# A change to a kernel

A Trainium2 kernel in raw Bass. Each change is traced through the code before it is run; then its result is given, and at the end why.

## The inputs

From the reference program:

~~~python
kernel_name = 'mk_dlrm_tower_d1_rec_r8_c2f529'
~~~

The reference program's inputs, by name, type and shape:

~~~text
dense_ctx: float32 [512, 16]
ids: int32 [512, 39]
tbl_0: float32 [12500, 32]
tbl_1: float32 [12500, 32]
tbl_2: float32 [12500, 32]
tbl_3: float32 [1000, 32]
tbl_4: float32 [1250, 32]
tbl_5: float32 [1000, 32]
tbl_6: float32 [125000, 32]
tbl_7: float32 [1000, 32]
tbl_8: float32 [12500, 32]
tbl_9: float32 [12500, 32]
tbl_10: float32 [125000, 32]
tbl_11: float32 [1000, 32]
tbl_12: float32 [125000, 32]
tbl_13: float32 [12500, 32]
tbl_14: float32 [125000, 32]
tbl_15: float32 [12500, 32]
tbl_16: float32 [12500, 32]
tbl_17: float32 [125000, 32]
tbl_18: float32 [1250, 32]
tbl_19: float32 [1250, 32]
tbl_20: float32 [12500, 32]
tbl_21: float32 [125000, 32]
tbl_22: float32 [1000, 32]
tbl_23: float32 [1000, 32]
tbl_24: float32 [1250, 32]
tbl_25: float32 [1250, 32]
tbl_26: float32 [12500, 32]
tbl_27: float32 [1250, 32]
tbl_28: float32 [1000, 32]
tbl_29: float32 [1250, 32]
tbl_30: float32 [1250, 32]
tbl_31: float32 [1000, 32]
tbl_32: float32 [12500, 32]
tbl_33: float32 [12500, 32]
tbl_34: float32 [12500, 32]
tbl_35: float32 [1000, 32]
tbl_36: float32 [1250, 32]
tbl_37: float32 [1000, 32]
tbl_38: float32 [12500, 32]
W_top1: float32 [416, 512]
b_top1: float32 [512]
W_top2: float32 [512, 256]
b_top2: float32 [256]
W_top3: float32 [256, 1]
L0_rec_W0: float32 [1521, 200]
L0_rec_W1: float32 [3900, 200]
L0_rec_W2: float32 [3900, 200]
L0_rec_b0: float32 [200]
L0_rec_b1: float32 [200]
L0_rec_b2: float32 [200]
~~~

## The kernel

This version passes the check below. Lines that stand in the diff are not repeated here, as marked.

~~~python
from contextlib import ExitStack
import concourse.bass as bass
from concourse import mybir
F32 = mybir.dt.float32
F32R = mybir.dt.float32r
I32 = mybir.dt.int32
U32 = mybir.dt.uint32
ALU = mybir.AluOpType
ACT = mybir.ActivationFunctionType
AX = mybir.AxisListType
BATCH, FIELDS, DIM = 512, 39, 32
HIDDEN, MIX = 100, 200
CONTEXT, TOP1, TOP2 = 16, 512, 256
P = 128
GROUPS, FIELD_TILES = 5, 8
LANES, HIDDEN_TILES = 25, 4
ROWS = GROUPS * LANES
CHUNK_BATCH = 8
CHUNK = CHUNK_BATCH * DIM
CHUNKS = BATCH // CHUNK_BATCH
BLOCKS = CHUNK // P
GATHERS = 3
GATHER = FIELDS * CHUNK_BATCH // GATHERS
assert GATHER * GATHERS == FIELDS * CHUNK_BATCH and GATHER <= P
UNIT = 4
UNITS_OF_LAYER = [FIELD_TILES // UNIT, FIELD_TILES * HIDDEN_TILES // UNIT, FIELD_TILES * HIDDEN_TILES // UNIT]
UNITS_PER_STEP = sum(UNITS_OF_LAYER)
PASSES_PER_STEP = 3
WHOLE = {1: 3}
# ... lines 30 to 36 stand in the diff
NUMBER = {p: n for n, p in enumerate(ORDER)}
IS_WHOLE = [WHOLE.get(layer) == n for layer, _ in ORDER for n in range(UNITS_OF_LAYER[layer])]
FIRST_UNIT = {p: sum(UNITS_OF_LAYER[q[0]] for q in ORDER[:n]) for n, p in enumerate(ORDER)}
LOOP_FIRST = 3
class Pass:
    def __init__(self, layer, chunk, like=None):
        self.layer, self.chunk = layer, chunk
# ... lines 44 to 50 stand in the diff
            return NUMBER[layer, self.chunk - back]
        return self.chunk * PASSES_PER_STEP + (NUMBER[layer, self.like - back] - self.like * PASSES_PER_STEP)
    def unit(self, n=0):
        first = FIRST_UNIT[self.layer, self.like] + n
        return first if self.fixed else self.chunk * UNITS_PER_STEP + (first - self.like * UNITS_PER_STEP)
    def whole(self, n):
        return WHOLE.get(self.layer) == n
    def split(self, n, fixed=False):
        first = IS_WHOLE[:FIRST_UNIT[self.layer, self.like] + n].count(False)
        return first if self.fixed or fixed else self.chunk * SPLIT_PER_STEP + (first - self.like * SPLIT_PER_STEP)
    def slot(self, n):
        return self.split(n, fixed=True) % SLOTS
    def before_in_slot(self, n):
        unit = FIRST_UNIT[self.layer, self.like] + n
        same = [u for u in range(unit) if IS_WHOLE[u] == self.whole(n)]
        places = 1 if self.whole(n) else SLOTS
# ... lines 67 to 96 stand in the diff
            like = LOOP_FIRST + s
            run(Segment(step_passes(c + s, like), step_passes(c + s - 1, like - 1), Pass(1, c + s + 1, like + 1)))
    last = CHUNKS - 1
    run(Segment([Pass(1, last), Pass(2, last - 1), Pass(2, last)], step_passes(last - 1, last - 1)))
def pair_runs():
    runs = []
    for g in range(GROUPS):
        for lane in range(3 * FIELD_TILES):
            field = FIELD_TILES * ((g + lane // FIELD_TILES) % GROUPS) + lane % FIELD_TILES
            p = g * LANES + lane
            if field >= FIELDS:
                continue
            if runs and runs[-1][0] + runs[-1][2] == p and runs[-1][1] + runs[-1][2] == field:
                runs[-1][2] += 1
            else:
# ... lines 112 to 132 stand in the diff
        def sb(stack, name, shape, dt=F32):
            return stack.enter_context(nc.sbuf_tensor(name, shape, dt))
        def sem(name):
            return whole.enter_context(nc.semaphore(name))
        x_rows = nc.dram_tensor("x_rows", (CHUNKS, FIELDS, CHUNK), F32, kind="Internal").ap()
        w = [sb(whole, f"w{layer}_split", [P, (UNITS_OF_LAYER[layer] - (layer in WHOLE)) * UNIT, 2, MIX], F32R)
             for layer in range(3)]
        w_whole = sb(whole, "w_whole", [P, len(WHOLE), UNIT, MIX])
        mixed = sb(whole, "mixed", [P, 4, BATCH])
        sums = sb(whole, "sums", [P, 4, CHUNK_BATCH])
        hidden_bias = sb(whole, "hidden_bias", [P, 2, HIDDEN_TILES])
        direct_bias = sb(whole, "direct_bias", [P, 4])
        top1_bias = sb(whole, "top1_bias", [P, TOP1 // P])
        top2_bias = sb(whole, "top2_bias", [P, TOP2 // P])
        ident = sb(whole, "ident", [P, P])
        all_ids = sb(whole, "all_ids", [P, CHUNKS, GATHERS], I32)
        first_rows = sb(whole, "first_rows", [P, GATHERS], I32)
        rows_now = sb(whole, "rows_now", [P, GATHERS], I32)
        gathered = sb(whole, "gathered", [P, GATHERS, DIM])
        with ExitStack() as main:
            fields = [None] * SLOTS
            fields[1] = sb(main, "fields1", [P, FIELD_TILES, CHUNK])
            hidden1 = sb(main, "hidden1", [P, HIDDEN_TILES, CHUNK])
            fields[0] = sb(main, "fields0", [P, FIELD_TILES, CHUNK])
            pair = sb(main, "pair", [P, CHUNK])
            z = [sb(main, f"z{n}", [P, UNIT, CHUNK]) for n in range(SLOTS)]
            z_hi = [sb(main, f"z_hi{n}", [P, UNIT, CHUNK], F32R) for n in range(SLOTS)]
            z_lo = [sb(main, f"z_lo{n}", [P, UNIT, CHUNK], F32R) for n in range(SLOTS)]
            z_whole = sb(main, "z_whole", [P, UNIT, CHUNK])
            cross = sb(main, "cross", [P, BLOCKS, MIX])
            total = sb(main, "total", [P, BLOCKS, MIX])
# ... lines 164 to 170 stand in the diff
        top1 = sb(closing, "top1", [P, 4, TOP1])
        top1_context = sb(closing, "top1_context", [P, TOP1])
        context = sb(closing, "context", [P, BATCH])
        top2 = sb(closing, "top2", [P, TOP1 // P, TOP2])
        top3 = sb(closing, "top3", [P, TOP2 // P])
        t1 = sb(closing, "t1", [P, TOP1 // P, BATCH])
        t2 = sb(closing, "t2", [P, TOP2 // P, BATCH])
# ... lines 178 to 184 stand in the diff
        w_lo_made = sem("w_lo_made")
        small_loaded = sem("small_loaded")
        ids_loaded = sem("ids_loaded")
        padding_zero = sem("padding_zero")
        rows_made = sem("rows_made")
        rows_gathered = sem("rows_gathered")
        rows_stored = sem("rows_stored")
        fields_loaded = sem("fields_loaded")
        pair_loaded = sem("pair_loaded")
        products_made = sem("products_made")
        hi_made = sem("hi_made")
        lo_made = sem("lo_made")
        units_mixed = sem("units_mixed")
        cross_copied = sem("cross_copied")
        totals_made = sem("totals_made")
        totals_spread = sem("totals_spread")
        passes_turned = sem("passes_turned")
# ... lines 202 to 208 stand in the diff
        waits_passed = {"sp": sem("sp_waits_passed"), "pool": sem("pool_waits_passed")}
        block = whole.enter_context(nc.Block())
        def wait_alone(engine, name, semaphore, count):
            engine.wait_ge(semaphore, count)
# ... lines 213 to 222 stand in the diff
                wait_alone(sp, "sp", rows_stored, c * 16 + 16)
                for g in range(GROUPS):
                    n = min(FIELD_TILES, FIELDS - FIELD_TILES * g)
                    rows = x_rows[bass.ds(c, 1), FIELD_TILES * g:FIELD_TILES * g + n, :]
                    sp.dma_start(fields[like % SLOTS][LANES * g:LANES * (g + 1), 0:n, :],
                                 rows.to_broadcast([LANES, n, CHUNK])).then_inc(fields_loaded, 16)
                for p, f, n in PAIR_RUNS:
                    sp.dma_start(pair[p:p + n, :],
                                 x_rows[bass.ds(c, 1), f:f + n, :].rearrange("c f s -> (c f) s")
                                 ).then_inc(pair_loaded, 16)
            def store_sums(p):
# ... lines 234 to 262 stand in the diff
                        last_user = Pass(0, 1) if p.fixed and p.chunk == 1 else Pass(2, p.chunk - 2, p.like - 2)
                        wait_alone(sp, "sp", products_made, last_user.unit(last_user.units))
# ... lines 265 to 276 stand in the diff
            sp.dma_start(out, y_row[0:1, :]).then_inc(y_stored, 16)
            sp.wait_ge(y_stored, 16)
        @block.gpsimd
        def _(pool):
            pool.wait_ge(ids_loaded, 32)
            with pool.Fori(0, CHUNKS) as c:
                pool.tensor_tensor(rows_now[0:GATHER, :],
                                   all_ids[0:GATHER, bass.ds(c, 1), :].rearrange("p c q -> p (c q)"),
                                   first_rows[0:GATHER, :], ALU.add).then_inc(rows_made, 1)
                wait_alone(pool, "pool", rows_made, c + 1)
                for q in range(GATHERS):
                    pool.indirect_dma_start(
                        out=gathered[0:GATHER, q, :], out_offset=None, in_=table,
                        in_offset=bass.IndirectOffsetOnAxis(ap=rows_now[0:GATHER, q:q + 1].bitcast(U32), axis=0),
                    ).then_inc(rows_gathered, 16)
                wait_alone(pool, "pool", rows_gathered, c * (16 * GATHERS) + 16 * GATHERS)
                pool.dma_start(x_rows[bass.ds(c, 1), :, :].rearrange("c f (b d) -> (c f b) d", d=DIM)
                               .rearrange("(q p) d -> p q d", p=GATHER),
                               gathered[0:GATHER]).then_inc(rows_stored, 16)
                wait_alone(pool, "pool", rows_stored, c * 16 + 16)
        @block.scalar
        def _(act):
            act.dma_start(all_ids[0:GATHER], ids).then_inc(ids_loaded, 16)
# ... lines 300 to 312 stand in the diff
                if p.before_in_slot(n) is not None:
                    act.wait_ge(units_mixed, p.before_in_slot(n))
                act.activation(z_hi[p.slot(n)][0:ROWS], z[p.slot(n)][0:ROWS], ACT.Copy).then_inc(hi_made, 1)
            def copy_cross(p):
                act.wait_ge(units_mixed, p.unit(p.units))
                act.activation(cross[:], mix[p.bank][:, :, MIX:2 * MIX], ACT.Copy).then_inc(cross_copied, 1)
            def spread_total(p):
                act.wait_ge(totals_made, p.number() + 1)
                for b in range(BLOCKS):
                    lanes = total[:, b, 0:HIDDEN].rearrange("p (j l) -> p j l", j=HIDDEN_TILES).unsqueeze(2)
                    last = act.activation(spread[:, b].rearrange("p j (g l) -> p j g l", g=GROUPS),
                                          lanes.to_broadcast([P, HIDDEN_TILES, GROUPS, LANES]), ACT.Copy)
                last.then_inc(totals_spread, 1)
# ... lines 326 to 334 stand in the diff
                turned = turned_direct(p)
                for half, k in enumerate(range(rows.start, rows.stop)):
                    last = act.activation(turned[:, half], turned[:, half], ACT.Relu,
# ... lines 338 to 344 stand in the diff
                        copy_cross(ended[ADD])
                    if SPREAD in ended and ended[SPREAD].layer < 2:
# ... lines 347 to 387 stand in the diff
                    if n == 0:
                        dve.wait_ge(pair_loaded, p.chunk * (16 * len(PAIR_RUNS)) + 16 * len(PAIR_RUNS))
                        dve.wait_ge(fields_loaded, p.chunk * (16 * GROUPS) + 16 * GROUPS)
                    other = pair[0:ROWS, :]
# ... lines 392 to 398 stand in the diff
                elif not p.fixed or p.split(n) >= SLOTS:
                    dve.wait_ge(lo_made, p.split(n) + 1 - SLOTS)
                place = z_whole if p.whole(n) else z[p.slot(n)]
                dve.tensor_tensor(place[0:ROWS], fields[p.like % SLOTS][0:ROWS, i:i + UNIT, :],
                                  other.unsqueeze(1).to_broadcast([ROWS, UNIT, CHUNK]),
                                  ALU.mult).then_inc(products_made, 1)
            def make_lo(p, n):
                dve.wait_ge(hi_made, p.split(n) + 1)
                if p.before_in_slot(n) is not None:
                    dve.wait_ge(units_mixed, p.before_in_slot(n))
                dve.tensor_tensor(z_lo[p.slot(n)][0:ROWS], z[p.slot(n)][0:ROWS],
                                  z_hi[p.slot(n)][0:ROWS].bitcast(F32), ALU.subtract).then_inc(lo_made, 1)
            def add_cross(p):
                dve.wait_ge(cross_copied, p.number() + 1)
                if not p.fixed or p.number() > 0:
                    dve.wait_ge(passes_turned, p.number())
                dve.tensor_tensor(total[:], mix[p.bank][:, :, 0:MIX], cross[:], ALU.add).then_inc(totals_made, 1)
            def sum_columns(p):
                dve.wait_ge(passes_activated, p.number() + 1)
                if not p.fixed or p.chunk > 0:
                    dve.wait_ge(sums_stored[p.layer], p.chunk * 16)
                dve.tensor_reduce(sums[0:HIDDEN, direct_rows(p.layer), :],
                                  turned_direct(p).rearrange("p h (b d) -> p h b d", d=DIM),
                                  AX.X, ALU.add).then_inc(passes_summed, 1)
# ... lines 423 to 429 stand in the diff
                        add_cross(ended[ADD])
                    if SUM in ended:
# ... lines 432 to 454 stand in the diff
                        pe.wait_ge(whole_loaded, 16 * len(WHOLE))
                    for k in range(UNIT):
                        for b in range(BLOCKS):
                            mm = pe.matmul(mix[p.bank][:, b, 0:MIX], z_whole[0:ROWS, k, P * b:P * (b + 1)],
                                           w_whole[0:ROWS, list(WHOLE).index(p.layer), k, :], start=False,
# ... lines 460 to 473 stand in the diff
                mm.then_inc(units_mixed, 1)
            def hidden_passes(p):
                before = sum(q[0] < 2 for q in ORDER[:NUMBER[p.layer, p.like]])
                return before if p.fixed else p.chunk * 2 + (before - 2 * p.like)
            def turn(p):
                if p.layer < 2:
# ... lines 480 to 485 stand in the diff
                            at = CHUNK * (j % 2) + P * b
                            pe.transpose(mix[p.bank][0:ROWS, j // 2, at:at + P], spread[:, b, j, :], ident[:])
                    halves = range(2) if p.layer == 2 else (1,)
                    for h, half in enumerate(halves):
                        last = pe.transpose(turned_direct(p)[:, h, P * b:P * (b + 1)],
# ... lines 491 to 524 stand in the diff
    def given(name):
        return np.asarray(inputs[name])
    tables = [given(f"tbl_{f}") for f in range(FIELDS)]
    starts = np.cumsum([0] + [t.shape[0] for t in tables[:-1]]).astype(np.int32)
    by_row = np.repeat(starts, CHUNK_BATCH).reshape(GATHERS, GATHER)
    by_chunk = given("ids").reshape(CHUNKS, CHUNK_BATCH, FIELDS).transpose(0, 2, 1).reshape(CHUNKS, GATHERS, GATHER)
    arrays = {
        "table": np.concatenate(tables),
        "dense_t": np.ascontiguousarray(given("dense_ctx").T),
        "ids": np.ascontiguousarray(by_chunk.transpose(2, 0, 1)),
        "table_start": np.ascontiguousarray(by_row.T),
# ... lines 536 to 542 stand in the diff
        for turn in range(3):
            other = (g + turn) % GROUPS
# ... lines 545 to 560 stand in the diff
    arrays["bias_direct"] = np.ascontiguousarray(
        np.stack([biases[0][HIDDEN:], biases[1][HIDDEN:], biases[2][:HIDDEN], biases[2][HIDDEN:]], axis=1))
    arrays["w_top1"] = given("W_top1")
    arrays["b_top1"] = np.ascontiguousarray(given("b_top1").reshape(TOP1 // P, P).T)
    arrays["w_top2"] = given("W_top2")
    arrays["b_top2"] = np.ascontiguousarray(given("b_top2").reshape(TOP2 // P, P).T)
    arrays["w_top3"] = np.ascontiguousarray(given("W_top3").reshape(TOP2 // P, P).T)
    return arrays
def kernel(**inputs):
    import concourse.bacc as bacc
    from concourse.bass_utils import run_bass_kernel_spmd
    nc = bacc.Bacc("TRN2", target_bir_lowering=False, num_devices=1)
    arrays = lay_out(inputs)
    aps = {name: nc.dram_tensor(name, a.shape, mybir.dt.from_np(a.dtype), kind="ExternalInput").ap()
           for name, a in arrays.items()}
    out = nc.dram_tensor("out", (BATCH, 1), F32, kind="ExternalOutput").ap()
    tower(nc, out=out.rearrange("b one -> one b"), **aps)
    result = run_bass_kernel_spmd(nc, [arrays], core_ids=[0])
    return result.results[0]["out"]
~~~

## The check

Each version is built for the chip and then run in the instruction-level simulator with its race detector on. The run must end, and the outputs must be finite and agree with the reference within bounds. A version can fail by a data race, a semaphore race, a deadlock, NaN or inf, wrong values, a read of memory that it has not written, or a refusal by the build. The simulator fills memory that was never written with NaN and refuses most reads of bytes that still belong to an earlier tile.

## Change 1, to the kernel above

~~~diff
--- before.py
+++ after.py
@@ -30,7 +30,7 @@
 SPLIT_PER_STEP = UNITS_PER_STEP - len(WHOLE)
 SLOTS = 3
 ADD, SPREAD, TURN, ACTIVATE, SUM = SLOTS, SLOTS + 1, 3, SLOTS + 3, SLOTS + 4
-ORDER = [(0, 0), (1, 0), (0, 1)]
+ORDER = [(0, 0), (0, 1), (1, 0)]
 for _c in range(1, CHUNKS - 1):
     ORDER += [(1, _c), (0, _c + 1), (2, _c - 1)]
 ORDER += [(1, CHUNKS - 1), (2, CHUNKS - 2), (2, CHUNKS - 1)]
@@ -44,7 +44,7 @@
         self.fixed = isinstance(chunk, int)
         self.like = chunk if self.fixed else like
         self.units = UNITS_OF_LAYER[layer]
-        self.bank = 0 if self.fixed and (layer, chunk) == ORDER[-1] else layer
+        self.bank = {(0, 1): 2, ORDER[-1]: 0}.get((layer, chunk) if self.fixed else None, layer)
     def number(self, layer=None, back=0):
         layer = self.layer if layer is None else layer
         if self.fixed:
@@ -67,30 +67,35 @@
         return None if len(same) < places else self.unit(n) + (same[-places] + 1 - unit)
 def step_passes(c, like):
     return [Pass(1, c, like), Pass(0, c + 1, like + 1), Pass(2, c - 1, like - 1)]
+class Idle:
+    def __init__(self, units):
+        self.units = units
 class Segment:
-    def __init__(self, passes, behind=(), ahead=None, fresh=False, weights=range(0)):
-        self.passes, self.behind, self.ahead = passes, list(behind), ahead
-        self.fresh, self.weights = fresh, weights
+    def __init__(self, passes, behind=(), ahead=None, fresh=False, pieces=None):
+        self.steps = passes
+        self.passes, self.behind, self.ahead = [p for p in passes if isinstance(p, Pass)], list(behind), ahead
+        self.fresh, self.pieces = fresh, pieces or {}
     def timeline(self):
-        units = [(p, n) for p in self.passes for n in range(p.units)]
+        units = [(p if isinstance(p, Pass) else None, n) for p in self.steps for n in range(p.units)]
         ends, at = {}, 0
         for p in reversed(self.behind):
             at -= p.units
             ends[at + p.units - 1] = p
         at = 0
-        for p in self.passes:
+        for p in self.steps:
             at += p.units
-            ends[at - 1] = p
+            if isinstance(p, Pass):
+                ends[at - 1] = p
         following = units[1:] + [(self.ahead, 0) if self.ahead else (None, 0)]
         steps = [(p, n, q, m) for (p, n), (q, m) in zip(units, following)]
         if not self.ahead:
             steps += [(None, 0, None, 0)] * SUM
         for k, (p, n, q, m) in enumerate(steps):
-            yield p, n, q, m, {k - e: done for e, done in ends.items() if k > e}
+            yield p, n, q, m, {k - e: done for e, done in ends.items() if k > e}, self.pieces.get(k, ())
 def run_segments(engine, run):
-    run(Segment([Pass(0, 0)], fresh=True, weights=PIECES_1))
-    run(Segment([Pass(1, 0), Pass(0, 1)], fresh=True, weights=PIECES_2))
-    run(Segment(step_passes(1, 1), (), Pass(1, 2), fresh=True))
+    opening = [Pass(0, 0), Idle(1), Pass(0, 1), Idle(ACTIVATE - UNITS_OF_LAYER[0] - 2), Pass(1, 0)]
+    run(Segment(opening, (), Pass(1, 1), fresh=True, pieces=PIECES_AFTER))
+    run(Segment(step_passes(1, 1), [p for p in opening if isinstance(p, Pass)], Pass(1, 2)))
     run(Segment(step_passes(2, 2), step_passes(1, 1), Pass(1, 3)))
     with engine.Fori(LOOP_FIRST, CHUNKS - 1 - (SLOTS - 1), SLOTS) as c:
         for s in range(SLOTS):
@@ -112,21 +117,13 @@
                 runs.append([p, field, 1])
     return runs
 PAIR_RUNS = pair_runs()
-PIECES = [(0, 0)] + [(layer, j) for layer in (1, 2) for j in range(HIDDEN_TILES)]
-PIECES_1 = range(1, 1 + HIDDEN_TILES)
-PIECES_2 = range(1 + HIDDEN_TILES, 1 + 2 * HIDDEN_TILES)
-def raw_place(n):
-    return (0, 1) if n == 0 else ((n - 1) % 2, 2 + (n - 1) // 2)
-def piece_tiles(n):
-    layer, j = PIECES[n]
-    whole_tile = WHOLE[layer] * UNIT if layer in WHOLE else None
-    first = FIELD_TILES * j
-    if whole_tile is None or first + FIELD_TILES <= whole_tile:
-        return slice(0, FIELD_TILES), slice(first, first + FIELD_TILES)
-    if first < whole_tile:
-        return slice(0, whole_tile - first), slice(first, whole_tile)
-    return slice(0, FIELD_TILES), slice(first - UNIT, first - UNIT + FIELD_TILES)
-assert FIELD_TILES == 2 * UNIT and 0 not in WHOLE and all(n % 2 for n in WHOLE.values())
+PIECES = [(layer, n) for layer in range(3) for n in range(UNITS_OF_LAYER[layer]) if WHOLE.get(layer) != n]
+RAWS = 3
+PIECES_BEFORE = range(0, 8)
+PIECES_AFTER = {1: range(8, 14), 8: range(14, 15), 9: range(15, 16), 10: range(16, len(PIECES))}
+def split_places(layer, n):
+    first = UNIT * (n - (n > WHOLE.get(layer, n)))
+    return slice(first, first + UNIT)
 def tower(nc, table, dense_t, ids, table_start, identity, w0, w0_mirror, w1, w2, bias_hidden, bias_direct,
           w_top1, b_top1, w_top2, b_top2, w_top3, out):
     with ExitStack() as whole:
@@ -164,7 +161,8 @@
             spread = sb(main, "spread", [P, BLOCKS, HIDDEN_TILES, ROWS])
             hidden2 = [sb(main, "hidden2_0", [P, HIDDEN_TILES, CHUNK])]
             with ExitStack() as opening:
-                raw = [sb(opening, f"raw{n}", [P, FIELD_TILES, MIX]) for n in range(2)]
+                raw = [sb(opening, f"raw{n}", [P, UNIT, MIX]) for n in range(RAWS)]
+            mirror = [z[n + 1][:, :, 0:MIX] for n in range(UNITS_OF_LAYER[0])]
             fields[2] = sb(main, "fields2", [P, FIELD_TILES, CHUNK])
             hidden2 += [sb(main, f"hidden2_{n}", [P, HIDDEN_TILES, CHUNK]) for n in (1, 2)]
         closing = whole.enter_context(ExitStack())
@@ -178,7 +176,8 @@
         y_row = sb(closing, "y_row", [P, BATCH])
         mix = [whole.enter_context(nc.psum_tensor(f"mix{n}", [P, BLOCKS, 2 * CHUNK], F32)) for n in range(3)]
         direct = [whole.enter_context(nc.psum_tensor(f"direct{n}", [P, 2 * CHUNK], F32)) for n in range(2)]
-        raw_loaded = [sem(f"raw_loaded{n}") for n in range(2)]
+        raw_loaded = [sem(f"raw_loaded{n}") for n in range(RAWS)]
+        mirror_loaded = sem("mirror_loaded")
         w0_folded = sem("w0_folded")
         whole_loaded = sem("whole_loaded")
         w_hi_made = sem("w_hi_made")
@@ -202,7 +201,7 @@
         passes_activated = sem("passes_activated")
         passes_summed = sem("passes_summed")
         sums_stored = [sem(f"sums_stored{n}") for n in range(3)]
-        top_loaded = sem("top_loaded")
+        top1_loaded, top23_loaded = sem("top1_loaded"), sem("top23_loaded")
         t1_mixed, t1_made = sem("t1_mixed"), sem("t1_made")
         t2_mixed, t2_made = sem("t2_mixed"), sem("t2_made")
         y_mixed, y_made, y_stored = sem("y_mixed"), sem("y_made"), sem("y_stored")
@@ -213,10 +212,16 @@
             engine.sem_inc(waits_passed[name], 1)
         def direct_rows(layer):
             return slice(2, 4) if layer == 2 else slice(layer, layer + 1)
+        def hidden_of(p):
+            if p.layer == 1:
+                return hidden2[p.like % SLOTS]
+            return hidden2[2] if p.fixed and p.chunk == 0 else hidden1
         def turned_direct(p):
             if p.layer == 2:
                 return mix[p.bank][0:HIDDEN, 0, :].rearrange("p (h s) -> p h s", h=2)
             return direct[p.layer][0:HIDDEN, 0:CHUNK].unsqueeze(1)
+        def t1_bank(m):
+            return mix[1 + m // 2][:, m % 2]
         @block.sync
         def _(sp):
             def load_fields(c, like):
@@ -234,29 +239,31 @@
                 wait_alone(sp, "sp", passes_summed, p.number() + 1)
                 sp.dma_start(mixed[0:HIDDEN, direct_rows(p.layer), bass.ds(p.chunk * CHUNK_BATCH, CHUNK_BATCH)],
                              sums[0:HIDDEN, direct_rows(p.layer), :]).then_inc(sums_stored[p.layer], 16)
-            sp.dma_start(raw[0][0:ROWS], w0[:, 0]).then_inc(raw_loaded[0], 16)
-            sp.dma_start(raw[1][0:ROWS], w0_mirror[:, 0]).then_inc(raw_loaded[1], 16)
+            def load_raw(n):
+                layer, unit = PIECES[n]
+                if n >= RAWS:
+                    sp.wait_ge(w_lo_made, n + 1 - RAWS)
+                sp.dma_start(raw[n % RAWS][0:ROWS], (w0, w1, w2)[layer][:, unit]).then_inc(raw_loaded[n % RAWS], 16)
+            for n in range(UNITS_OF_LAYER[0]):
+                load_raw(n)
+                sp.dma_start(mirror[n][0:ROWS], w0_mirror[:, n]).then_inc(mirror_loaded, 16)
+            load_raw(2)
             for k, layer in enumerate(WHOLE):
-                j, half = divmod(WHOLE[layer], 2)
-                source = (w1, w2)[layer - 1]
-                sp.dma_start(w_whole[0:ROWS, k], source[:, j, UNIT * half:UNIT * (half + 1)]
-                             ).then_inc(whole_loaded, 16)
+                sp.dma_start(w_whole[0:ROWS, k], (w0, w1, w2)[layer][:, WHOLE[layer]]).then_inc(whole_loaded, 16)
             for tile, source in [(hidden_bias[0:ROWS], bias_hidden), (direct_bias[0:HIDDEN], bias_direct),
                                  (top1_bias[:], b_top1), (top2_bias[:], b_top2)]:
                 sp.dma_start(tile, source).then_inc(small_loaded, 16)
             sp.dma_start(ident[:], identity).then_inc(small_loaded, 16)
+            for n in PIECES_BEFORE[3:]:
+                load_raw(n)
             sp.wait_ge(padding_zero, 3)
             load_fields(0, 0)
-            def load_raw(n):
-                layer, j = PIECES[n]
-                sp.wait_ge(w_lo_made, max(n - 1, 1))
-                tiles, _ = piece_tiles(n)
-                sp.dma_start(raw[raw_place(n)[0]][0:ROWS, tiles], (w1, w2)[layer - 1][:, j, tiles]
-                             ).then_inc(raw_loaded[raw_place(n)[0]], 16)
-            for n in PIECES_1:
+            for n in range(PIECES_BEFORE.stop, PIECES_BEFORE.stop + 6):
                 load_raw(n)
             sp.wait_ge(products_made, UNITS_OF_LAYER[0])
             load_fields(1, 1)
+            for n in range(PIECES_BEFORE.stop + 6, len(PIECES)):
+                load_raw(n)
             def run(segment):
                 for p in segment.passes:
                     if p.layer == 1 and (not p.fixed or 0 < p.chunk < CHUNKS - 1):
@@ -265,12 +272,13 @@
                         load_fields(p.chunk + 1, p.like + 1)
                 for p in segment.behind[-1:] + (segment.passes[:-1] if segment.ahead else segment.passes):
                     store_sums(p)
-                if segment.weights == PIECES_1:
-                    load_raw(PIECES_2[0])
-                    load_raw(PIECES_2[1])
-                if segment.weights == PIECES_2:
-                    load_raw(PIECES_2[2])
-                    load_raw(PIECES_2[3])
+                    if segment.ahead is None and p.layer == 1:
+                        sp.wait_ge(products_made, p.unit(p.units))
+                        sp.dma_start(top1[0:HIDDEN], w_top1[0:4 * HIDDEN, :].rearrange("(k p) n -> p k n", p=HIDDEN)
+                                     ).then_inc(top1_loaded, 16)
+                        sp.dma_start(top1_context[0:CONTEXT], w_top1[4 * HIDDEN:, :]).then_inc(top1_loaded, 16)
+                        sp.dma_start(context[0:CONTEXT], dense_t).then_inc(top1_loaded, 16)
+                if segment.pieces:
                     sp.wait_ge(padding_zero, 4)
             run_segments(sp, run)
             sp.wait_ge(y_made, 1)
@@ -300,13 +308,12 @@
             act.dma_start(first_rows[0:GATHER], table_start).then_inc(ids_loaded, 16)
             def split_weights(pieces):
                 for n in pieces:
-                    buffer, loads = raw_place(n)
-                    tiles, places = piece_tiles(n)
-                    if n == 0:
-                        act.wait_ge(w0_folded, 1)
+                    layer, unit = PIECES[n]
+                    if layer == 0:
+                        act.wait_ge(w0_folded, n + 1)
                     else:
-                        act.wait_ge(raw_loaded[buffer], 16 * loads)
-                    act.activation(w[PIECES[n][0]][0:ROWS, places, 0, :], raw[buffer][0:ROWS, tiles], ACT.Copy
+                        act.wait_ge(raw_loaded[n % RAWS], 16 * (n // RAWS) + 16)
+                    act.activation(w[layer][0:ROWS, split_places(layer, unit), 0, :], raw[n % RAWS][0:ROWS], ACT.Copy
                                    ).then_inc(w_hi_made, 1)
             def make_hi(p, n):
                 act.wait_ge(products_made, p.unit(n) + 1)
@@ -326,9 +333,8 @@
             def activate(p):
                 act.wait_ge(passes_turned, p.number() + 1)
                 if p.layer < 2:
-                    tiles = hidden1 if p.layer == 0 else hidden2[p.like % SLOTS]
                     for j in range(HIDDEN_TILES):
-                        act.activation(tiles[0:ROWS, j, :],
+                        act.activation(hidden_of(p)[0:ROWS, j, :],
                                        mix[p.bank][0:ROWS, j // 2, CHUNK * (j % 2):CHUNK * (j % 2 + 1)], ACT.Relu,
                                        bias=hidden_bias[0:ROWS, p.layer, j:j + 1])
                 rows = direct_rows(p.layer)
@@ -338,7 +344,7 @@
                                           bias=direct_bias[0:HIDDEN, k:k + 1])
                 last.then_inc(passes_activated, 1)
             def run(segment):
-                for p, n, _, _, ended in segment.timeline():
+                for p, n, _, _, ended, pieces in segment.timeline():
                     if ACTIVATE in ended:
                         activate(ended[ACTIVATE])
                     if ADD in ended:
@@ -347,41 +353,41 @@
                         spread_total(ended[SPREAD])
                     if p and not p.whole(n):
                         make_hi(p, n)
-                split_weights(segment.weights)
-            split_weights(range(1))
+                    split_weights(pieces)
+            split_weights(PIECES_BEFORE)
             act.wait_ge(small_loaded, 16 * 5)
             run_segments(act, run)
             act.wait_ge(products_made, CHUNKS * UNITS_PER_STEP)
-            act.dma_start(top1[0:HIDDEN], w_top1[0:4 * HIDDEN, :].rearrange("(k p) n -> p k n", p=HIDDEN)
-                          ).then_inc(top_loaded, 16)
-            act.dma_start(top1_context[0:CONTEXT], w_top1[4 * HIDDEN:, :]).then_inc(top_loaded, 16)
-            act.dma_start(context[0:CONTEXT], dense_t).then_inc(top_loaded, 16)
-            act.dma_start(top2[:], w_top2.rearrange("(k p) n -> p k n", p=P)).then_inc(top_loaded, 16)
-            act.dma_start(top3[:], w_top3).then_inc(top_loaded, 16)
+            act.dma_start(top2[:], w_top2.rearrange("(k p) n -> p k n", p=P)).then_inc(top23_loaded, 16)
+            act.dma_start(top3[:], w_top3).then_inc(top23_loaded, 16)
             for m in range(TOP1 // P):
                 act.wait_ge(t1_mixed, m + 1)
-                act.activation(t1[:, m], mix[m // 2][:, m % 2], ACT.Relu, bias=top1_bias[:, m:m + 1]).then_inc(t1_made, 1)
+                act.activation(t1[:, m], t1_bank(m), ACT.Relu, bias=top1_bias[:, m:m + 1]).then_inc(t1_made, 1)
             for m in range(TOP2 // P):
                 act.wait_ge(t2_mixed, m + 1)
-                act.activation(t2[:, m], mix[2][:, m], ACT.Relu, bias=top2_bias[:, m:m + 1]).then_inc(t2_made, 1)
+                act.activation(t2[:, m], direct[m][:], ACT.Relu, bias=top2_bias[:, m:m + 1]).then_inc(t2_made, 1)
             act.wait_ge(y_mixed, 1)
-            act.activation(y_row[0:1, :], direct[0][0:1, :], ACT.Copy).then_inc(y_made, 1)
+            act.activation(y_row[0:1, :], mix[0][0:1, 0, :], ACT.Copy).then_inc(y_made, 1)
         @block.vector
         def _(dve):
             first_row = (FIELDS // FIELD_TILES) * LANES // 32 * 32
             dve.memset(pair[:], 0.0).then_inc(padding_zero, 1)
             for n in range(2):
                 dve.memset(fields[n][first_row:P, FIELD_TILES - 1, :], 0.0).then_inc(padding_zero, 1)
-            dve.wait_ge(raw_loaded[0], 16)
-            dve.wait_ge(raw_loaded[1], 16)
-            dve.tensor_tensor(raw[0][0:ROWS], raw[0][0:ROWS], raw[1][0:ROWS], ALU.add).then_inc(w0_folded, 1)
+            for n in range(UNITS_OF_LAYER[0]):
+                dve.wait_ge(raw_loaded[n], 16)
+                dve.wait_ge(mirror_loaded, 16 * UNITS_OF_LAYER[0])
+                dve.tensor_tensor(raw[n][0:ROWS], raw[n][0:ROWS], mirror[n][0:ROWS], ALU.add).then_inc(w0_folded, 1)
             def split_weights(pieces):
                 for n in pieces:
-                    split = w[PIECES[n][0]]
-                    tiles, places = piece_tiles(n)
+                    layer, unit = PIECES[n]
+                    split = w[layer][0:ROWS, split_places(layer, unit)]
                     dve.wait_ge(w_hi_made, n + 1)
-                    dve.tensor_tensor(split[0:ROWS, places, 1, :], raw[raw_place(n)[0]][0:ROWS, tiles],
-                                      split[0:ROWS, places, 0, :].bitcast(F32), ALU.subtract).then_inc(w_lo_made, 1)
+                    dve.tensor_tensor(split[:, :, 1, :], raw[n % RAWS][0:ROWS], split[:, :, 0, :].bitcast(F32),
+                                      ALU.subtract).then_inc(w_lo_made, 1)
+                    if n == len(PIECES) - 1:
+                        dve.wait_ge(w_lo_made, len(PIECES))
+                        dve.memset(fields[2][first_row:P, FIELD_TILES - 1, :], 0.0).then_inc(padding_zero, 1)
             def make_products(p, n):
                 j, i = divmod(n * UNIT, FIELD_TILES)
                 if p.layer == 0:
@@ -392,7 +398,7 @@
                 else:
                     if n == 0:
                         dve.wait_ge(passes_activated, p.number(p.layer - 1) + 1)
-                    other = (hidden1 if p.layer == 1 else hidden2[p.like % SLOTS])[0:ROWS, j, :]
+                    other = hidden_of(Pass(p.layer - 1, p.chunk, p.like))[0:ROWS, j, :]
                 if p.whole(n):
                     if p.before_in_slot(n) is not None:
                         dve.wait_ge(units_mixed, p.before_in_slot(n))
@@ -423,7 +429,7 @@
             def run(segment):
                 if segment.fresh:
                     make_products(segment.passes[0], 0)
-                for p, n, q, m, ended in segment.timeline():
+                for p, n, q, m, ended, pieces in segment.timeline():
                     if q:
                         make_products(q, m)
                     if ADD in ended:
@@ -432,23 +438,19 @@
                         sum_columns(ended[SUM])
                     if p and not p.whole(n):
                         make_lo(p, n)
-                split_weights(segment.weights)
-                if segment.weights == PIECES_2:
-                    dve.wait_ge(w_lo_made, len(PIECES))
-                    dve.memset(fields[2][first_row:P, FIELD_TILES - 1, :], 0.0).then_inc(padding_zero, 1)
-            split_weights(range(1))
+                    split_weights(pieces)
+            split_weights(PIECES_BEFORE)
             run_segments(dve, run)
         @block.tensor
         def _(pe):
             def mix_unit(p, n):
-                if n == 0:
-                    if p.fixed:
-                        pe.wait_ge(w_lo_made, 1 if p.layer == 0 else len(PIECES) if p.layer == 2 else 2)
-                    if not p.fixed or p.chunk > 0:
-                        banks_last = p.number(back=1) if p.bank == p.layer else p.number(layer=p.bank)
-                        pe.wait_ge(passes_summed, banks_last + 1)
-                if p.fixed and (p.layer, p.chunk) == (1, 0) and n % 2 == 0:
-                    pe.wait_ge(w_lo_made, 2 + n // 2)
+                if n == 0 and p.layer == 2 and p.fixed and p.chunk == 0:
+                    pe.wait_ge(passes_summed, NUMBER[0, 1] + 1)
+                elif n == 0 and not (p.fixed and (p.layer, p.chunk) in ORDER[:3]):
+                    banks_last = p.number(back=1) if p.bank == p.layer else p.number(layer=p.bank)
+                    pe.wait_ge(passes_summed, banks_last + 1)
+                if p.fixed and p.chunk == 0 and not p.whole(n):
+                    pe.wait_ge(w_lo_made, PIECES.index((p.layer, n)) + 1)
                 if p.whole(n):
                     pe.wait_ge(products_made, p.unit(n) + 1)
                     if p.fixed:
@@ -460,14 +462,14 @@
                                            stop=(n == p.units - 1 and k == UNIT - 1), skip_group_check=True)
                     mm.then_inc(units_mixed, 1)
                     return
-                first = n * UNIT - (UNIT if n > WHOLE.get(p.layer, n) else 0)
+                weights = w[p.layer][0:ROWS, split_places(p.layer, n)]
                 for made, part, columns in ((hi_made, z_hi, 2), (lo_made, z_lo, 1)):
                     pe.wait_ge(made, p.split(n) + 1)
                     for k in range(UNIT):
                         for b in range(BLOCKS):
                             mm = pe.matmul(mix[p.bank][:, b, 0:columns * MIX],
                                            part[p.slot(n)][0:ROWS, k, P * b:P * (b + 1)],
-                                           w[p.layer][0:ROWS, first + k, 0:columns, :].rearrange("p c n -> p (c n)"),
+                                           weights[:, k, 0:columns, :].rearrange("p c n -> p (c n)"),
                                            start=(n == 0 and k == 0 and part is z_hi),
                                            stop=(n == p.units - 1 and k == UNIT - 1 and part is z_lo),
                                            skip_group_check=True)
@@ -480,6 +482,8 @@
                     pe.wait_ge(totals_spread, hidden_passes(p) + 1)
                 else:
                     pe.wait_ge(totals_made, p.number() + 1)
+                if p.fixed and (p.layer, p.chunk) == (0, 1):
+                    pe.wait_ge(passes_summed, 1)
                 for b in range(BLOCKS):
                     if p.layer < 2:
                         for j in range(HIDDEN_TILES):
@@ -491,34 +495,38 @@
                                             total[:, b, HIDDEN * half:HIDDEN * (half + 1)], ident[:])
                 last.then_inc(passes_turned, 1)
             def run(segment):
-                for p, n, _, _, ended in segment.timeline():
+                for p, n, _, _, ended, pieces in segment.timeline():
                     if TURN in ended:
                         turn(ended[TURN])
                     if p:
                         mix_unit(p, n)
             pe.wait_ge(small_loaded, 16 * 5)
             run_segments(pe, run)
-            pe.wait_ge(top_loaded, 16 * 5)
-            for n in range(3):
-                pe.wait_ge(sums_stored[n], 16 * CHUNKS)
+            pe.wait_ge(top1_loaded, 16 * 3)
+            pe.wait_ge(sums_stored[0], 16 * CHUNKS)
+            pe.wait_ge(sums_stored[1], 16 * CHUNKS)
             for m in range(TOP1 // P):
                 columns = slice(P * m, P * (m + 1))
-                pe.matmul(mix[m // 2][:, m % 2], top1_context[0:CONTEXT, columns], context[0:CONTEXT, :],
-                          start=True, stop=False)
-                for k in range(4):
-                    mm = pe.matmul(mix[m // 2][:, m % 2], top1[0:HIDDEN, k, columns], mixed[0:HIDDEN, k, :],
+                pe.matmul(t1_bank(m), top1_context[0:CONTEXT, columns], context[0:CONTEXT, :], start=True, stop=False)
+                for k in range(2):
+                    pe.matmul(t1_bank(m), top1[0:HIDDEN, k, columns], mixed[0:HIDDEN, k, :], start=False, stop=False)
+            pe.wait_ge(sums_stored[2], 16 * CHUNKS)
+            for m in range(TOP1 // P):
+                for k in range(2, 4):
+                    mm = pe.matmul(t1_bank(m), top1[0:HIDDEN, k, P * m:P * (m + 1)], mixed[0:HIDDEN, k, :],
                                    start=False, stop=(k == 3))
                 mm.then_inc(t1_mixed, 1)
+            pe.wait_ge(top23_loaded, 16 * 2)
             for m in range(TOP2 // P):
                 for k in range(TOP1 // P):
                     if m == 0:
                         pe.wait_ge(t1_made, k + 1)
-                    mm = pe.matmul(mix[2][:, m], top2[:, k, P * m:P * (m + 1)], t1[:, k], start=(k == 0),
+                    mm = pe.matmul(direct[m][:], top2[:, k, P * m:P * (m + 1)], t1[:, k], start=(k == 0),
                                    stop=(k == TOP1 // P - 1))
                 mm.then_inc(t2_mixed, 1)
             for k in range(TOP2 // P):
                 pe.wait_ge(t2_made, k + 1)
-                mm = pe.matmul(direct[0][0:1, :], top3[:, k:k + 1], t2[:, k], start=(k == 0), stop=(k == TOP2 // P - 1))
+                mm = pe.matmul(mix[0][0:1, 0, :], top3[:, k:k + 1], t2[:, k], start=(k == 0), stop=(k == TOP2 // P - 1))
             mm.then_inc(y_mixed, 1)
 def lay_out(inputs):
     import numpy as np
@@ -536,7 +544,7 @@
         "identity": np.eye(P, dtype=np.float32),
     }
     raw = given("L0_rec_W0").reshape(FIELDS, FIELDS, MIX)
-    w0 = np.zeros((ROWS, 1, FIELD_TILES, MIX), raw.dtype)
+    w0 = np.zeros((ROWS, FIELD_TILES, MIX), raw.dtype)
     w0_mirror = np.zeros_like(w0)
     for g in range(GROUPS):
         m = slice(FIELD_TILES * g, min(FIELD_TILES * (g + 1), FIELDS))
@@ -545,16 +553,16 @@
             n = slice(FIELD_TILES * other, min(FIELD_TILES * (other + 1), FIELDS))
             p = g * LANES + turn * FIELD_TILES
             rows = slice(p, p + n.stop - n.start)
-            w0[rows, 0, 0:m.stop - m.start] = raw[m, n].transpose(1, 0, 2)
+            w0[rows, 0:m.stop - m.start] = raw[m, n].transpose(1, 0, 2)
             if turn:
-                w0_mirror[rows, 0, 0:m.stop - m.start] = raw[n, m]
-    arrays["w0"], arrays["w0_mirror"] = w0, w0_mirror
+                w0_mirror[rows, 0:m.stop - m.start] = raw[n, m]
+    arrays["w0"], arrays["w0_mirror"] = (a.reshape(ROWS, -1, UNIT, MIX) for a in (w0, w0_mirror))
     for layer in (1, 2):
         raw = given(f"L0_rec_W{layer}").reshape(FIELDS, HIDDEN, MIX)
         padded = np.zeros((GROUPS * FIELD_TILES, HIDDEN, MIX), raw.dtype)
         padded[:FIELDS] = raw
         tiled = padded.reshape(GROUPS, FIELD_TILES, HIDDEN_TILES, LANES, MIX).transpose(0, 3, 2, 1, 4)
-        arrays[f"w{layer}"] = np.ascontiguousarray(tiled.reshape(ROWS, HIDDEN_TILES, FIELD_TILES, MIX))
+        arrays[f"w{layer}"] = np.ascontiguousarray(tiled.reshape(ROWS, -1, UNIT, MIX))
     biases = [given(f"L0_rec_b{n}") for n in range(3)]
     by_lane = np.stack([b[:HIDDEN].reshape(HIDDEN_TILES, LANES).T for b in biases[:2]], axis=1)
     arrays["bias_hidden"] = np.ascontiguousarray(np.tile(by_lane, (GROUPS, 1, 1)))
~~~

### Trace

1. Hunks in order.
 - `ORDER` opens `(0,0),(0,1),(1,0)`; `Pass.bank` sends (0,1) to mix[2].
 - `Idle`, `Segment.steps` and `pieces` alter the timeline; one opening segment replaces two, and segment (1,1) loses `fresh=True` and gains `behind`.
 - `PIECES` becomes 17 unit-sized pieces, with three `raw` buffers; `mirror` lies in z[1], z[2].
 - Semaphores: raw_loaded×3, mirror_loaded, top1_loaded/top23_loaded. `hidden_of` puts (0,0) in hidden2[2]; `t1_bank` uses mix[1], mix[2].
 - SP: new raw loads, and top1 loads inside `run`.
 - ACT and DVE: per-step weight splits, fold per unit.
 - PE: new waits in `mix_unit` and `turn`; closing matmuls regrouped, t2 in direct, y in mix[0].
 - `lay_out`: w0, w1, w2 reshaped by unit.

2. Opening timeline. UNITS_OF_LAYER = [2,8,8], ADD=3, SPREAD=4, TURN=3, ACTIVATE=6, SUM=7. Steps: k=0,1 (0,0); k=2 idle; k=3,4 (0,1); k=5,6 idle (6-2-2=2); k=7..14 (1,0). `ends` = {1:(0,0), 4:(0,1), 14:(1,0)}. Thus (0,0) has ADD and TURN at 4, SPREAD 5, ACTIVATE 7, SUM 8; (0,1) has ADD and TURN at 7, SPREAD 8, ACTIVATE 10, SUM 11. Nothing of (1,0) is retired in this segment, because `ahead` is set and the tail `[(None, 0, None, 0)] * SUM` is skipped.

3. Are weight pieces loaded and split in time? Layer 0 gives 2, layer 1 gives 7, layer 2 gives 8: 17. Pieces 0..7 go before the segment, 8..13 at k=1, 14, 15, 16 at k=8, 9, 10. SP loads piece n after w_lo_made ≥ n-2, so piece 16 needs 14, which k=1 supplies. Pieces 3..7 need at most 5, before `load_fields(0, 0)`; none needs fields. PE waits `PIECES.index((p.layer, n)) + 1`; (1,7) is index 8, so it needs 9, present after k=1. This closes.

4. Is mirror overwritten while still read? make_products writes z[1] only after DVE has passed `dve.wait_ge(w_hi_made, n + 1)` for pieces 0 and 1, and ACT makes those after `act.wait_ge(w0_folded, n + 1)`. Both folds are complete by then; closed.

5. Does hidden2[2] overlap raw? raw occupies 3·4·200·4 = 9600 bytes from the base the opening stack frees; fields2 takes 8192, hidden2_1 ends at 12288, hidden2_2 lies from 12288. With the stack allocation that the printed `with` lines imply, there is no overlap with live raw data.

6. Does the opening pass through k=7 and 8? DVE at k=6 makes (1,0) unit 0 after passes_activated ≥ 1. ACT at k=7 activates (0,0) after passes_turned ≥ 1, from PE at k=4, which needs totals_spread ≥ 1 from ACT k=5, which needs totals_made ≥ 1 from DVE k=4. No cycle. PE at k=7 runs turn((0,1)): it wants totals_spread ≥ 2 (ACT k=8, after DVE's add_cross at k=7) and the new `pe.wait_ge(passes_summed, 1)` (DVE k=8). ACT's make_hi of unit 4 needs only units_mixed ≥ 2, already 4. DVE's products of units 5 and 6 need lo_made ≥ 3 and ≥ 4, its own work. Both arrive; PE goes on through (1,0).

7. Is direct[0] or mix[2] overwritten early? direct[0] is guarded by that wait. mix[2] goes from (0,1) to (2,0), guarded by `pe.wait_ge(passes_summed, NUMBER[0, 1] + 1)` = 2. hidden1, now written by (0,1) at k=10, is read by (1,1) after passes_activated ≥ 2. cross and spread for (0,1) are rewritten after ACT has waited totals_made 1 and passes_turned 1. All close.

8. Handover to segment 2. Its passes are (1,1), (0,2), (2,0), and behind gives `ends[-1]` = (1,0), `ends[-9]` = (0,1), `ends[-11]` = (0,0). The true (0,1) distance is 11 because idles are missing from `behind`; does that retire it again? At k=0 the key is 9, past SUM=7, so no.

9. Bank of (1,1): the dict does not name it, so bank 1, the bank (1,0) has just filled. What does PE wait for? At k=0, `ended` is {1:(1,0), 9:(0,1), 11:(0,0)}; TURN=3 is absent, so no turn. Then mix_unit((1,1), 0). (1,1) is ORDER[3], outside `ORDER[:3]`, so the branch runs: `banks_last = p.number(back=1)` = NUMBER[1,0] = 2, and `pe.wait_ge(passes_summed, banks_last + 1)` asks for 3.

10. Who brings passes_summed to 3? Only sum_columns increments it, once per pass: (0,0) and (0,1) make 2. The third is (1,0), on DVE at k=6 of segment 2, and it begins with `dve.wait_ge(passes_activated, p.number() + 1)` = 3. ACT raises that in activate((1,0)) at k=5, after `act.wait_ge(passes_turned, p.number() + 1)` = 3. passes_turned is raised to 3 only by PE's turn((1,0)), which stands at k=2 of segment 2, since 2-(-1)=3. PE's own stream puts the k=0 wait before it.

11. Could turn((1,0)) have come earlier? In the opening, ends[14] would need k=17, while the last step is 14. Could another instruction count as the third sum? No; all passes have distinct numbers, and the DVE stream takes them in order. PE therefore waits on its own later instruction. The old arrangement placed (0,1) after (1,0) and flushed each opening segment with SUM empty steps, so this wait was then already met; in the steady loop ten units separate (1,c) from (1,c+1). The new order puts no unit between (1,0) and (1,1).

12. Remaining places. Closing t1 uses mix[1], mix[2], while y uses mix[0] after t2; context matmuls start after sums_stored[0] and [1], and k=2,3 after sums_stored[2]. `lay_out`'s reshape to (ROWS, units, UNIT, MIX) matches `[:, unit]`. None of the closing code is reached. Some printed gaps, such as the load waits in SP, do not bear on the PE cycle.

13. Weighing. No earlier race or unwritten read was found in the opening. The cycle PE (passes_summed ≥ 3) → DVE sum of (1,0) → ACT activate → PE turn of (1,0), behind the wait, is met on every schedule. The forecast is that the run hangs at the first unit of pass (1,1).

Verdict before the run: it deadlocks (chance of passing: 3 in 100).

### Result

The version deadlocked.

~~~text
DeadlockException: Deadlock detected!
simulate(): machine quiescent with 11 timeline(s) still parked — deadlock:
  Core 0: DVE waits for ACT, ACT waits for PE, PE waits for DVE.
  The program has branches, so an instruction said to be still to come may never run.
  Core 0: DVE is stuck at I-1452 (EventSemaphore, just before kernel.py:415): hi_made (Sem117) is 14 and must be >= 15. ACT I-617 (Activation, kernel.py:322) would add 1, but ACT is stuck at it; 104 more instructions would add to it.
  Core 0: ACT is stuck at I-617 (Activation, kernel.py:322): units_mixed (Sem119) is 12 and must be >= 13. PE I-2743 (Matmult, kernel.py:470) would add 1, but comes 16 instructions after I-2726, where PE is stuck; 113 more instructions would add to it.
  Core 0: PE is stuck at I-2726 (EventSemaphore, just before kernel.py:470): passes_summed (Sem125) is 2 and must be >= 3. DVE I-1462 (TensorReduce, kernel.py:426) would add 1, but comes 6 instructions after I-1452, where DVE 
~~~

## Trying a fix

Steps 9 to 11 found it: PE at I-2726, with `passes_summed` 2 of 3, is the wait before pass (1,1). The DVE and ACT waits follow from it. A repair must put units before that wait; moving (0,2) forward does so, with its output kept off `hidden1`.

~~~diff
--- before.py
+++ after.py
@@ -31,6 +31,6 @@
 SLOTS = 3
 ADD, SPREAD, TURN, ACTIVATE, SUM = SLOTS, SLOTS + 1, 3, SLOTS + 3, SLOTS + 4
-ORDER = [(0, 0), (0, 1), (1, 0)]
-for _c in range(1, CHUNKS - 1):
+ORDER = [(0, 0), (0, 1), (1, 0), (0, 2), (1, 1), (2, 0)]
+for _c in range(2, CHUNKS - 1):
     ORDER += [(1, _c), (0, _c + 1), (2, _c - 1)]
 ORDER += [(1, CHUNKS - 1), (2, CHUNKS - 2), (2, CHUNKS - 1)]
@@ -67,4 +67,6 @@
         return None if len(same) < places else self.unit(n) + (same[-places] + 1 - unit)
 def step_passes(c, like):
+    if like == 1:
+        return [Pass(0, c + 1, like + 1), Pass(1, c, like), Pass(2, c - 1, like - 1)]
     return [Pass(1, c, like), Pass(0, c + 1, like + 1), Pass(2, c - 1, like - 1)]
 class Idle:
@@ -95,5 +97,5 @@
 def run_segments(engine, run):
     opening = [Pass(0, 0), Idle(1), Pass(0, 1), Idle(ACTIVATE - UNITS_OF_LAYER[0] - 2), Pass(1, 0)]
-    run(Segment(opening, (), Pass(1, 1), fresh=True, pieces=PIECES_AFTER))
+    run(Segment(opening, (), Pass(0, 2), fresh=True, pieces=PIECES_AFTER))
     run(Segment(step_passes(1, 1), [p for p in opening if isinstance(p, Pass)], Pass(1, 2)))
     run(Segment(step_passes(2, 2), step_passes(1, 1), Pass(1, 3)))
@@ -216,5 +218,5 @@
             if p.layer == 1:
                 return hidden2[p.like % SLOTS]
-            return hidden2[2] if p.fixed and p.chunk == 0 else hidden1
+            return hidden2[2] if p.fixed and p.chunk in (0, 2) else hidden1
         def turned_direct(p):
             if p.layer == 2:
~~~

PE turns (1,0) at k=2 before the wait for 3. ACT reaches its activation at k=5 with units 0 and 1 mixed; k=5 is the whole unit, so DVE reaches the sum at k=6 without another `hi_made`. That margin is exact. (0,2) would overwrite `hidden1` under (1,1), so it uses `hidden2[2]`, free until (1,2) is activated. The risk is a fault of the opening or closing that the deadlock hid. Chance of passing: 77 in 100.

The patched version passed the check.

The run confirms that the opening, the moved pass (0,2), the loop and the closing code run through; it was not run on a chip. The patch cures the cycle and keeps the new opening, but (1,1) starts two units later and still waits for the sum of (1,0). "A repair must put units before that wait" is too strong: by the printed timeline, enough idle steps after (1,0), with (1,0) retired only once, would do too (not run). The margin rests on `WHOLE = {1: 3}`.

## Why change 1 failed

A wait is met only if nothing that it needs stands later in the waiting engine's own stream. Here `banks_last` names the pass just before (1,1), so the wait comes ahead of that pass's `turn`. Before the change, (0,1) stood between the two layer-1 passes, and the SUM empty steps at the end of each opening segment retired everything.

A chip would hang too (not run): the waits are circular in the program, and the Trainium skill's page "Debugging Trainium Hangs" lists an unsatisfiable set of semaphore waits as a usual cause of a hang.

The trace in hindsight. The forecast was right. Steps 9 and 10 decided it, and they hold. The cycle in step 13 through ACT's activation is a true dependency, but ACT parks earlier, on the reuse of a z_hi slot, and DVE behind it, which the trace did not follow; PE parks where the trace says. The first run already showed that the opening segment's units are all mixed. The closing code of step 12 was not reached then; the patched version ran it and passed. Step 5 rests on how the allocator places tensors, inferred from the printed `with` lines; the passing run agrees with it but does not test it alone.

To carry over. When passes of a software pipeline are reordered or a flush is dropped, list for each pass the last user of its PSUM bank, and check that this user's turn comes, in PE's own stream, before the wait that protects the bank, and that the sum the wait asks for needs nothing that PE issues after it.
